# A change to a kernel

A Trainium2 kernel in raw Bass. Each change is traced through the code before it is run; then its result is given, and at the end why.

## The inputs

From the reference program:

~~~python
kernel_name = 'mk_adj_ffn_d2_adj_r2_13e86f'
~~~

The reference program's inputs, by name, type and shape:

~~~text
x: float32 [128, 128, 128]
adj: int32 [128, 128]
L0_gnn_W: float32 [128, 128]
L0_gnn_a: float32 [256, 1]
L0_ffn_gamma: float32 [128]
L0_ffn_beta: float32 [128]
L0_ffn_Wr: float32 [128, 8]
L0_ffn_br: float32 [8]
L0_ffn_W1: float32 [8, 128, 256]
L0_ffn_b1: float32 [8, 256]
L0_ffn_W2: float32 [8, 256, 128]
L0_ffn_b2: float32 [8, 128]
L1_gnn_W: float32 [128, 128]
L1_gnn_a: float32 [256, 1]
L1_ffn_router_w: float32 [32, 128]
L1_ffn_router_b: float32 [32]
L1_ffn_W1: float32 [32, 128, 32]
L1_ffn_b1: float32 [32, 32]
L1_ffn_W2: float32 [32, 32, 128]
L1_ffn_b2: float32 [32, 128]
~~~

## The kernel

This version passes the check below. Parts that the changes do not touch are left out, as marked.

~~~python
from contextlib import ExitStack
import concourse.bass as bass
from concourse import mybir
F32 = mybir.dt.float32
BF16 = mybir.dt.bfloat16
I32 = mybir.dt.int32
U32 = mybir.dt.uint32
ALU = mybir.AluOpType
ACT = mybir.ActivationFunctionType
AX = mybir.AxisListType
P = 128
NGRAPH = 128
G = 4
T = G * P
NG = NGRAPH // G
NTOK = NGRAPH * P
E0, H0 = 8, 256
E1, H1 = 32, 32
EPS = 1e-5
SLOPE = (0.2, 0.01)
MASKED = -(2.0 ** 100)
REGION = NTOK + 2 * P
NB = (E0 * (E0 - 1) // 2, E1)
NTILE = (NTOK // P + NB[0] - 1, NTOK // P + NB[1])
QUADS = NTILE[1] // 4
DUMMY = (NB[0] // 2 * REGION, NB[1] // 2 * REGION)
ROW = 132
WLO, WHI, RS, ID = 128, 129, 130, 131
NOWHERE = 1 << 20
EW = H0 + 2
PW = 2 * EW
VW = H1 + 1 + P
NX, NS, ND = 7, 10, 4
BATCH = ([(0, 2), (2, 2)] + [(4 * b, 4) for b in range(1, NG // 4 - 1)] + [(NG - 4, 2), (NG - 2, 2)],
         [(2 * b, 2) for b in range(NG // 2)])
ORDER = [(l * NG + g, k) for l in range(2) for g, k in BATCH[l]]
OF_GROUP = {g + d: b for b, (g, k) in enumerate(ORDER) for d in range(k)}
LAST = {g + k - 1: b for b, (g, k) in enumerate(ORDER)}
def parts(b):
    g, k = ORDER[b]
    i = g % NG + k - 1 + 6
    if k < 4:
        return i, i, i, i + 1
    return (i, i + 1, i + 2, i + 3) if i < NG - 1 else (i, i + 1, i + 1, i + 2)
PART = [[{parts(b)[p]: b for b in range(len(ORDER)) if ORDER[b][0] // NG == l} for p in range(4)] for l in range(2)]
RB = 4 * G
LOGITS = (T - G * E0, T - G * E1)
def program(nc, x, adj, W_0, a_0, gamma, beta, Wr, br, W1_0, b1_0, W2_0, b2_0,
            W_1, a_1, rw, rb, W1_1, b1_1, W2_1, b2_1, out):
    with ExitStack() as ctx:
        def sb(name, shape, dt=F32):
            return ctx.enter_context(nc.sbuf_tensor(name, shape, dt))
        sems = {}
        def sem(name):
            if name not in sems:
                sems[name] = ctx.enter_context(nc.semaphore(name))
            return sems[name]
        def after(eng, name, n, per=1, k=None):
            if n >= 0:
                eng.wait_ge(sem(name), per * n + (per if k is None else k))
        bank = [ctx.enter_context(nc.psum_tensor(f"bank{i}", [P, T], F32)) for i in range(8)]
        TP, XP, HB, SM = bank[0], bank[1], bank[4], bank[7]
        SB, AB = bank[2:4], bank[5:7]
        xs0 = nc.dram_tensor("xs0", [DUMMY[0] + P, ROW], F32, kind="Internal").ap()
        xs1 = nc.dram_tensor("xs1", [DUMMY[1] + P, ROW], F32, kind="Internal").ap()
        xs = (xs0, xs1)
        x2d = nc.dram_tensor("x2d", [NTOK, P], F32, kind="Internal").ap()
        vpd = nc.dram_tensor("vpd", [E1 * P, VW], F32, kind="Internal").ap()
        wpd = nc.dram_tensor("wpd", [NB[0] * P, PW], F32, kind="Internal").ap()
# ... lines 70 to 74 left out
        below = sb("below", [P, P], BF16)
        sel96 = sb("sel96", [96, P], BF16)
        cmat = sb("cmat", [P, P])
        eps = sb("eps", [P, 2, 2 * G])
        neghalf = sb("neghalf", [P, 2 * G])
        mask = [sb(f"mask{l}", [P, P], BF16) for l in range(2)]
        wraw = [sb(f"wraw{l}", [P, P + 2]) for l in range(2)]
        wcat = [sb(f"wcat{l}", [P, P]) for l in range(2)]
# ... lines 83 to 104 left out
        iota = sb("iota", [P, E1 + 1])
# ... lines 106 to 113 left out
        xb = [sb(f"xb{s}", [P, G, P]) for s in range(NX)]
        xs_ = sb("xs_", [P, G, P])
        xT = sb("xT", [P, T])
        x1T = sb("x1T", [P, T])
        st = {k: sb(f"st{k}", [P, G, 6]) for k in "AC"}
        mv = sb("mv", [P, 2, G, 2])
        ve = sb("ve", [P, 2 * G])
        rstd = [sb(f"rstd{s}", [P, 2 * G]) for s in range(2)]
        hg = [sb(f"hg{s}", [P, T]) for s in range(3)]
        nmax = sb("nmax", [P, G])
        nm = sb("nm", [P, G])
        p1 = sb("p1", [P, G, P])
        p2 = sb("p2", [P, G, P])
        pm = sb("pm", [P, G, P])
        pt = sb("pt", [P, T])
        rsum = sb("rsum", [P, G])
        rinv = [sb(f"rinv{s}", [P, G]) for s in range(3)]
# ... lines 131 to 133 left out
        stag = [sb(f"stag{s}", [P, G, ROW]) for s in range(NS)]
# ... lines 135 to 138 left out
        ma = sb("ma", [P, RB])
        mb = sb("mb", [P, RB])
        k1 = sb("k1", [P, RB])
        k2 = sb("k2", [P, RB])
        sd = sb("sd", [P, RB])
        hd = sb("hd", [P, RB])
        th = sb("th", [P, RB])
        ka = sb("ka", [P, RB])
        kb = sb("kb", [P, RB])
        kc = sb("kc", [P, RB])
        pid = sb("pid", [P, RB])
        oh = sb("oh", [P, RB * NB[0]], BF16)
        base = [sb(f"base{s}", [P, E1]) for s in range(2)]
# ... lines 152 to 176 left out
        with ExitStack() as early:
            def raw(name, shape, dt=F32):
                return early.enter_context(nc.sbuf_tensor(name, shape, dt))
# ... lines 180 to 189 left out
        NXI, NW, NO = 16, 6, 8
        with ExitStack() as first_mixture:
            def fm(name, shape):
                return first_mixture.enter_context(nc.sbuf_tensor(name, shape, F32))
# ... lines 194 to 200 left out
        TX = [bank[0][:, 0:P], bank[1][:, 0:P]]
        HID = [bank[2][:, :].rearrange("p (j s) -> p j s", j=4), bank[3][:, :].rearrange("p (j s) -> p j s", j=4)]
        YB = [bank[4][:, 0:2 * P], bank[5][:, 0:2 * P]]
        NXQ, NOQ, NVQ = 8, 4, 5
# ... lines 205 to 209 left out
        TQ, HQ, YQ = bank[0], bank[1:3], bank[3:5]
        def numbers(engine, ap, top):
            return nc.values_load_multi_w_load_instructions(
                ap, engines=[engine], min_val=0, max_val=top,
                skip_runtime_bounds_check_because="the table is made from counts of rows")[1]
        def column(engine, l, k, t, top):
            n = min(8, NTILE[l] - t)
            return numbers(engine, tab[l][2 * k + t // P:2 * k + t // P + 1, t % P:t % P + n], top)
        def g4(t):
            return t[:, :].rearrange("p (g f) -> p g f", g=G)
# ... lines 220 to 222 left out
            def const(name, dst_, src):
                sp.dma_start(dst_, src).then_inc(sem(name), 16)
            def load(n):
                l, g = divmod(n, NG)
                after(sp, "x1", n - NX)
                sp.dma_start(xb[n % NX][:, :, :], xg[l][g]).then_inc(sem(f"x_in{n % NX}"), 16)
            def fills(l, half):
                sp.wait_ge(sem("fill_row"), l + 1)
                for r in numbers(mybir.EngineType.SP, filli[l][0:1, 16 * half:min(16 * half + 16, NB[l])], DUMMY[l] - P):
                    sp.dma_start(xs[l][bass.ds(r, P), :], pad[:, :]).then_inc(sem(f"filled{l}"), 16)
            def scattered(l):
                for s in range(NS):
                    uses = sum(1 for n in range((l + 1) * NG) if n % NS == s)
                    sp.wait_ge(sem(f"scattered{s}"), 16 * G * uses)
                sp.wait_ge(sem(f"filled{l}"), 16 * (NB[l] + 1))
# ... lines 238 to 314 left out
        def _(pool):
            pool.memset(ident[:, :], 0.0).then_inc(sem("zeroed"), 1)
            pool.wait_ge(sem("zeroed"), 1)
            pool.affine_select(out=ident[:, :], in_=ident[:, :], compare_op=ALU.not_equal, fill=1.0, base=0,
                               pattern=[[-1, P]], channel_multiplier=1).then_inc(sem("ident"), 1)
            pool.memset(neghalf[:, :], -0.5)
            pool.memset(eps[:, :, 0:G], EPS)
            pool.memset(eps[:, 0, G:], EPS * EPS / (1.0 + EPS))
            pool.memset(eps[:, 1, G:], EPS)
            pool.iota(revi[:, :], pattern=[[-1, E1]], base=E1, channel_multiplier=0)
            pool.iota(iotai[:, :], pattern=[[1, E1 + 1]], base=0, channel_multiplier=0)
            pool.iota(tcoli[:, :], pattern=[[P, 2]], base=0, channel_multiplier=1)
            pool.iota(regi[:, :], pattern=[[REGION, E1 // 2]], base=0, channel_multiplier=0).then_inc(sem("iotas"), 1)
            pool.memset(vt[:, :, :], 0.0).then_inc(sem("vt_zero"), 1)
            pool.memset(onesb[:, :], 1.0).then_inc(sem("onesb"), 1)
# ... lines 330 to 332 left out
                               pattern=[[1, P]], channel_multiplier=-1)
            pool.wait_ge(sem("pad"), 1)
            pool.memset(pad[:, ID:ID + 1].bitcast(I32), NOWHERE).then_inc(sem("pad"), 1)
            def spreads(l, i):
                n = l * NG + i
                e = l * (NG + 5) + i
                c = slice(0 if i < NG else G, 2 * G if i >= 5 else G)
                if i < NG:
                    after(pool, "momentsA", n)
                    after(pool, "xn_g", n - 2)
                if i >= 5:
                    after(pool, "momentsC", n - 5)
                    after(pool, "rstdC", n - 6)
                after(pool, "rstd", e - 1)
                pool.tensor_tensor(ve[:, c], mv[:, :, :, :].rearrange("p k g v -> p (k g) v")[:, c, 1],
                                   eps[:, l, c], ALU.add).then_inc(sem("var_eps"), 1)
                after(pool, "var_eps", e)
                pool.tensor_tensor(rstd[e % 2][:, c], ve[:, c], neghalf[:, c], ALU.pow).then_inc(sem("rstd"), 1)
                if i >= 5:
                    m = n - 5
                    s = m % NS
                    if m >= NS:
                        pool.wait_ge(sem(f"scattered{s}"), 16 * G * (m // NS))
                    after(pool, "rstd", e)
                    pool.tensor_copy(stag[s][:, :, RS], rstd[e % 2][:, G:]).then_inc(sem("rstdC"), 1)
                    pool.iota(stag[s][:, :, ID].bitcast(I32), pattern=[[P, G]], base=T * (i - 5),
                              channel_multiplier=1).then_inc(sem("ids"), 1)
            def scatter(n, half):
                l, g = divmod(n, NG)
                s, b = n % NS, OF_GROUP[n]
                after(pool, "dst", b)
                after(pool, "ids", n)
                for q in (2 * half, 2 * half + 1):
                    c = (n - ORDER[b][0]) * G + q
                    pool.indirect_dma_start(out=xs[l], out_offset=bass.IndirectOffsetOnAxis(ap=dst[b % ND][:, c:c + 1], axis=0),
                                            in_=stag[s][:, q, :], in_offset=None).then_inc(sem(f"scattered{s}"), 16)
            def graph_layer(l):
                leave = {}
                step = 0
                for g, k in BATCH[l]:
                    for d in range(k):
                        step = max(step + 1, parts(OF_GROUP[l * NG + g])[3])
                        leave[step] = g + d
                for i in range(max(leave) + 1):
                    if i < NG + 5:
                        spreads(l, i)
                    if i in leave:
                        scatter(l * NG + leave[i], 0)
                        scatter(l * NG + leave[i], 1)
            graph_layer(0)
            for t in range(NTILE[0]):
                after(pool, "ob", t)
# ... lines 385 to 396 left out
        def _(dve):
            links = [0]
            def link(op):
                op.then_inc(sem("link"), 1)
                links[0] += 1
                dve.wait_ge(sem("link"), links[0])
            def stats(k, n, src):
                l, g = divmod(n, NG)
                if k == "A":
                    after(dve, "var_eps", l * (NG + 5) + g - 1)
                elif n:
                    after(dve, "var_eps", l * (NG + 5) + g + 4 if g else NG + 4)
                for q in range(G):
                    last = dve.bn_stats(st[k][:, q, :], src[:, q, 0:P])
                link(last)
                for q in range(G):
                    last = dve.bn_aggr(mv[:, "AC".index(k), q, :], st[k][:, q, :])
                last.then_inc(sem(f"moments{k}"), 1)
# ... lines 415 to 434 left out
            def routing_weights(part):
                if part == 0:
                    dve.wait_ge(sem("route_in"), 16 * 6)
                    link(dve.tensor_scalar(gk[:, :], gcol[:, :], (1.0 + EPS) ** -0.5, None, ALU.mult))
                    dve.tensor_scalar(wrg[:, :], wr_sb[:, :], gk[:, 0:1], None, ALU.mult).then_inc(sem("gk"), 1)
                elif part == 1:
                    dve.wait_ge(sem("rwT_ps"), 1)
                    dve.tensor_copy(rwT[:, :], SM[:, 0:E1]).then_inc(sem("rwT"), 1)
                else:
                    dve.wait_ge(sem("wrc_ps"), 1)
                    dve.tensor_copy(wrc[0][:, :], SM[:, 0:E0])
                    dve.tensor_copy(wrc[1][:, :], SM[:, E0:E0 + E1])
                    dve.tensor_tensor(cl[0][:, :], SM[:, E0 + E1:E0 + E1 + E0], brrow[:, :], ALU.add).then_inc(sem("wrc"), 1)
# ... lines 448 to 453 left out
                dve.wait_ge(sem("iotas"), 1)
# ... lines 455 to 466 left out
            def second_bias(part):
                v = b2s[:, :, 0:P]
                def e8(t, lo, hi):
                    return t[lo:hi, :].rearrange("p (e d) -> p e d", e=E0)
                if part == 0:
                    dve.wait_ge(sem("b2_in"), 16)
                    link(dve.tensor_scalar(b2r[:, :], b2raw[:, :], -1.0, None, ALU.add))
                    link(dve.tensor_copy(b2h[:, :], b2r[:, :]))
                elif part == 1:
                    dve.tensor_copy(v[0:32, :, :], e8(b2h, 0, 32))
                    link(dve.tensor_tensor(b2raw[:, :], b2r[:, :], b2h[:, :], ALU.subtract))
                elif part == 2:
                    link(dve.tensor_copy(b2h[:, :], b2raw[:, :]))
                    dve.tensor_copy(v[32:64, :, :], e8(b2h, 32, 64))
                else:
                    link(dve.tensor_tensor(b2r[:, :], b2raw[:, :], b2h[:, :], ALU.subtract))
                    dve.tensor_copy(v[64:96, :, :], e8(b2r, 64, 96)).then_inc(sem("b2s"), 1)
            def expert_weights(part):
# ... lines 485 to 491 left out
                elif part == 1:
                    dve.wait_ge(sem("b1_ps"), 1)
                    dve.tensor_tensor(b1t[:, :], AB[1][0:E0 * 2, 0:P], b1row[:, :], ALU.add).then_inc(sem("b1t"), 1)
                else:
                    dve.wait_ge(sem("b1_ps"), 2)
                    dve.tensor_copy(w1c[:, :, H0:EW], AB[1][:, P:P + E0 * 2].rearrange("p (e c) -> p e c", e=E0)).then_inc(sem("w1c"), 1)
            def weights(n):
                after(dve, "exps", n)
                after(dve, "pt_ps", n - 1)
                after(dve, "er", n - 3)
                for q in range(G):
                    last = dve.scalar_tensor_tensor(pm[:, q, :], p1[:, q, :], 0.0, p2[:, q, :], ALU.max, ALU.max,
                                                    accum_out=rsum[:, q:q + 1])
                last.then_inc(sem("pm"), 1)
                after(dve, "pm", n)
                dve.reciprocal(rinv[n % 3][:, :], rsum[:, :]).then_inc(sem("rinv"), 1)
            def residual(n):
                l = n // NG
                after(dve, "er", n)
                if n >= NS:
                    dve.wait_ge(sem(f"scattered{n % NS}"), 16 * G * (n // NS))
                to = stag[n % NS][:, :, 0:P]
                if l == 0:
                    link(dve.scalar_tensor_tensor(qq[:, :, :], ee[:, :, :], 1.0, xb[n % NX][:, :, :], ALU.min, ALU.add))
                    dve.tensor_tensor(to, qq[:, :, :], rl[:, :, :], ALU.add).then_inc(sem("x1"), 1)
                else:
                    dve.tensor_tensor(to, xb[n % NX][:, :, :], rl[:, :, :], ALU.add).then_inc(sem("x1"), 1)
            def scores(n):
                l = n // NG
                after(dve, "s_ps", n)
                after(dve, "exps", n - 1)
                link(dve.reduce_max(nmax[:, :], g4(SB[n % 2]), AX.X, negate=True))
                dve.scalar_tensor_tensor(nm[:, :], nmax[:, :], SLOPE[l], nmax[:, :], ALU.mult, ALU.min).then_inc(sem("nm"), 1)
            def ge3(t, k, E):
                return t[:, 0:k * G * E].rearrange("p (g e) -> p g e", e=E)
            def logits(n):
                E = (E0, E1)[n // NG]
                g, k = ORDER[OF_GROUP[n]]
                after(dve, "lg_ps", n)
                after(dve, "rstdC", n)
                o = (n - g) * G
                dve.tensor_tensor(ge3(lgb, k, E)[:, o:o + G, :], SM[:, LOGITS[n // NG]:LOGITS[n // NG] + G * E].rearrange("p (g e) -> p g e", g=G),
                                  stag[n % NS][:, :, RS:RS + 1].broadcast_to([P, G, E]), ALU.mult).then_inc(sem("lg"), 1)
            def wide(c, k, E):
                return c[:, 0:k * G].unsqueeze(2).broadcast_to([P, k * G, E])
            def rows(t, k, E):
                return t[:, 0:E].unsqueeze(1).broadcast_to([P, k * G, E])
            def best(src, k, E, r, m, key):
                a, c = ge3(la, k, E), ge3(lk, k, E)
                link(dve.reduce_max(m[:, 0:k * G], src, AX.X))
                link(dve.tensor_tensor(a, src, wide(m, k, E), ALU.is_ge))
                link(dve.tensor_tensor(c, a, rows(r, k, E), ALU.mult))
                link(dve.reduce_max(key[:, 0:k * G], c, AX.X))
            def first0(b, k):
                E = E0
                L = ge3(lg, k, E)
                link(dve.tensor_tensor(L, ge3(lgb, k, E), rows(cl[0], k, E), ALU.add))
                best(L, k, E, rev[0], ma, k1)
            def second0(b, k):
                E = E0
                L = ge3(lg, k, E)
                link(dve.tensor_tensor(ge3(la, k, E), rows(rev[0], k, E), wide(k1, k, E), ALU.is_equal))
                link(dve.scalar_tensor_tensor(L, ge3(la, k, E), -1e38, L, ALU.mult, ALU.add))
                best(L, k, E, rev[0], mb, k2)
            def pair0(b, k):
                w = k * G
                dve.tensor_tensor(ka[:, 0:w], k1[:, 0:w], k2[:, 0:w], ALU.max)
                dve.tensor_tensor(kb[:, 0:w], k1[:, 0:w], k2[:, 0:w], ALU.min)
                dve.tensor_tensor(sd[:, 0:w], k1[:, 0:w], k2[:, 0:w], ALU.is_gt)
                after(dve, "th", b - 1)
                link(dve.tensor_tensor(hd[:, 0:w], ma[:, 0:w], mb[:, 0:w], ALU.subtract))
                dve.scalar_tensor_tensor(hd[:, 0:w], sd[:, 0:w], 0.5, hd[:, 0:w], ALU.subtract, ALU.mult).then_inc(sem("hd"), 1)
                link(dve.tensor_scalar(kc[:, 0:w], ka[:, 0:w], -0.5, 1.5, ALU.mult, ALU.add))
                link(dve.tensor_tensor(kc[:, 0:w], kc[:, 0:w], ka[:, 0:w], ALU.mult))
                link(dve.scalar_tensor_tensor(pid[:, 0:w], kc[:, 0:w], NB[0] - 1.0, kb[:, 0:w], ALU.add, ALU.subtract))
                after(dve, "rank_ps", b - 1)
                dve.tensor_tensor(ge3(oh, k, NB[0]), rows(iota, k, NB[0]), wide(pid, k, NB[0]), ALU.is_equal).then_inc(sem("oh"), 1)
            def route1(b, k):
                E = E1
                link(dve.tensor_tensor(ge3(lg, k, E), ge3(lgb, k, E), rows(cl[1], k, E), ALU.add))
                best(ge3(lg, k, E), k, E, rev[1], ma, k1)
                after(dve, "rank_ps", b - 1)
                dve.tensor_tensor(ge3(oh, k, E), rows(rev[1], k, E), wide(k1, k, E), ALU.is_equal).then_inc(sem("oh"), 1)
            def places(b):
                g, k = ORDER[b]
                l, w = g // NG, k * G
                B = NB[l]
                after(dve, "rank_ps", b)
                r = SM[:, 0:(w + 1) * B].rearrange("p (g e) -> p g e", e=B)
                old, new = base[b % 2], base[(b + 1) % 2]
                dve.tensor_tensor(new[:, 0:B], old[:, 0:B], r[:, w, :], ALU.add).then_inc(sem("base"), 1)
                dve.tensor_tensor(ge3(pos, k, B), r[:, 0:w, :], old[:, 0:B].unsqueeze(1).broadcast_to([P, w, B]),
                                  ALU.add).then_inc(sem("ranks_read"), 1)
                if l == 0:
                    after(dve, "th", b)
                    for h in range(k):
                        s = (g + h) % NS
                        t = th[:, h * G:(h + 1) * G]
                        dve.tensor_scalar(stag[s][:, :, WLO], t, 0.5, 0.5, ALU.mult, ALU.add)
                        dve.tensor_scalar(stag[s][:, :, WHI], t, -0.5, 0.5, ALU.mult, ALU.add)
                after(dve, "ranks_read", b)
                link(dve.tensor_tensor(ge3(posoh, k, B), ge3(pos, k, B), ge3(oh, k, B), ALU.mult))
                if b >= ND:
                    for m in range(ORDER[b - ND][0], sum(ORDER[b - ND])):
                        dve.wait_ge(sem(f"scattered{m % NS}"), 16 * G * (m // NS + 1))
                with nc.allow_low_precision(reason="row numbers are whole and below 2**24"):
                    dve.reduce_sum(dst[b % ND][:, 0:w], ge3(posoh, k, B), AX.X,
                                   apply_absolute_value=True).then_inc(sem("dst"), 1)
                after(dve, "base", b)
            def tile_table(l):
                B = NB[l]
# ... lines 603 to 651 left out
            def graph_layer(l):
                at = 0 if l == 0 else len(BATCH[0])
                for i in range(NG + 8):
                    n = l * NG + i
                    if l == 0 and 1 <= i <= 4:
                        if i <= 3:
                            routing_weights(i - 1)
                            expert_weights(i - 1)
                        if i == 1:
                            tables()
                    if i == 1:
                        dve.tensor_copy(base[at % 2][:, 0:NB[l]],
                                        first[l][:, :, :].rearrange("p a b -> p (a b)")).then_inc(sem("base0"), 1)
                        after(dve, "base0", l)
                    if 0 < n and i < NG:
                        dve.wait_ge(sem(f"x_in{n % NX}"), 16 * (n // NX + 1))
                        stats("A", n, xb[n % NX])
                    if l == 0 and 1 <= i <= 4:
                        second_bias(i - 1)
                    if i in PART[l][3]:
                        places(PART[l][3][i])
                    if 0 <= i - 6 < NG:
                        logits(n - 6)
                        if n - 6 in LAST:
                            after(dve, "lg", n - 6)
                    if l == 0:
                        for p, part in enumerate((first0, second0, pair0)):
                            if i in PART[0][p]:
                                b = PART[0][p][i]
                                part(b, ORDER[b][1])
                    elif i in PART[1][0]:
                        b = PART[1][0][i]
                        route1(b, ORDER[b][1])
                    if 0 <= i - 1 < NG:
                        scores(n - 1)
                    if 0 <= i - 2 < NG:
                        weights(n - 2)
                    if 0 <= i - 4 < NG:
                        residual(n - 4)
                        after(dve, "x1", n - 4)
                        stats("C", n - 4, stag[(n - 4) % NS])
                tile_table(l)
            graph_layer(0)
            def scaled(t):
                dve.wait_ge(sem(f"xi_in{t % NXI}"), 16 * (t // NXI + 1))
                after(dve, "xn_ps", t - 2)
                dve.tensor_scalar(xn[t % 2][:, :], xi[t % NXI][:, 0:P], xi[t % NXI][:, RS:RS + 1], None,
                                  ALU.mult).then_inc(sem("xn"), 1)
# ... lines 700 to 719 left out
            for i in range(QUADS + 2):
# ... lines 721 to 727 left out
                if j >= 0:
# ... lines 729 to 731 left out
                    dve.scalar_tensor_tensor(oq[j % NOQ][:, :, :], YQ[j % 2][:, :].rearrange("p (g f) -> p g f", g=G), 0.0, xq[j % NXQ][:, :, 0:P], ALU.max,
                                             ALU.add).then_inc(sem("oq"), 1)
        @block.scalar
        def _(act):
            act.wait_ge(sem("ident"), 1)
            act.activation(identb[:, :], ident[:, :], ACT.Copy).then_inc(sem("identb"), 1)
            def spare(k):
                after(act, "spare_ps", k)
                if k < 4:
                    act.activation(w1c[:, 2 * k:2 * k + 2, 0:H0], HB[:, :].rearrange("p (e h) -> p e h", e=2),
                                   ACT.Copy).then_inc(sem("spare"), 1)
                else:
                    act.wait_ge(sem("v2_in"), 16 * 3)
                    act.activation(vt[:, (k - 4) * 16:(k - 3) * 16, 0:H1], HB[:, :].rearrange("p (e h) -> p e h", e=16),
                                   ACT.Copy).then_inc(sem("spare"), 1)
            def graph_layer(l):
                for i in range(NG + 8):
                    n = l * NG + i
                    if l == 0 and 3 <= i < 9:
                        spare(i - 3)
                    if 0 <= i - 1 < NG:
                        after(act, "tx_ps", n - 1)
                        after(act, "s_ps", n - 2)
                        act.activation(xT[:, :], TP[:, :], ACT.Copy).then_inc(sem("xT"), 1)
                    if l == 0 and i - 1 in PART[0][2]:
                        b = PART[0][2][i - 1]
                        after(act, "hd", b)
                        act.activation(th[:, 0:ORDER[b][1] * G], hd[:, 0:ORDER[b][1] * G], ACT.Tanh).then_inc(sem("th"), 1)
                    if 0 <= i - 2 < NG:
                        m = n - 2
                        after(act, "nm", m)
                        after(act, "pm", m - 1)
                        S = g4(SB[m % 2])
                        for q in range(G):
                            act.activation(p1[:, q, :], S[:, q, :], ACT.Exp, bias=nm[:, q:q + 1])
                            last = act.activation(p2[:, q, :], S[:, q, :], ACT.Exp, bias=nm[:, q:q + 1], scale=SLOPE[l])
                        last.then_inc(sem("exps"), 1)
                    if 0 <= i - 4 < NG:
                        m = n - 4
                        after(act, "att_ps", m)
                        after(act, "rinv", m)
                        after(act, "x1", m - 1)
                        for q in range(G):
                            z = AB[m % 2][:, q * P:(q + 1) * P]
                            if l == 0:
                                act.activation(ee[:, q, :], z, ACT.Exp, scale=rinv[m % 3][:, q:q + 1])
                            last = act.activation(rl[:, q, :], z, ACT.Relu, scale=rinv[m % 3][:, q:q + 1])
                        last.then_inc(sem("er"), 1)
                    if 0 <= i - 5 < NG:
                        after(act, "x1_ps", n - 5)
                        after(act, "lg_ps", n - 6)
                        act.activation(x1T[:, :], XP[:, :], ACT.Copy).then_inc(sem("x1T"), 1)
                    if i < NG:
                        act.wait_ge(sem(f"x_in{n % NX}"), 16 * (n // NX + 1))
                        after(act, "rstd", l * (NG + 5) + i)
                        after(act, "tx_ps", n - 1)
                        for q in range(G):
                            last = act.activation(xs_[:, q, :], xb[n % NX][:, q, :], ACT.Copy, scale=rstd[(l * (NG + 5) + i) % 2][:, q:q + 1])
                        last.then_inc(sem("xn_g"), 1)
                    if 0 <= i - 1 < NG:
                        m = n - 1
                        after(act, "h_ps", m)
                        after(act, "att_ps", m - 3)
                        act.activation(hg[m % 3][:, :], HB[:, :], ACT.Copy).then_inc(sem("hg"), 1)
                    if 0 <= i - 2 < NG:
                        after(act, "pt_ps", n - 2)
                        after(act, "att_ps", n - 3)
                        act.activation(pt[:, :], XP[:, :], ACT.Copy).then_inc(sem("pt"), 1)
            def fills(l):
                act.wait_ge(sem("fill_row"), l + 1)
                for r in numbers(mybir.EngineType.Activation, filli[l][0:1, 16:NB[l]], DUMMY[l] - P):
                    act.dma_start(xs[l][bass.ds(r, P), :], pad[:, :]).then_inc(sem(f"filled{l}"), 16)
# ... lines 804 to 809 left out
                    c = (j // 2) * EW + H0 + j % 2
                    last = act.activation(hT[t % 2][:, j, :], HID[t % 2][:, j, :], ACT.Gelu, bias=wt[t % NW][:, c:c + 1])
                last.then_inc(sem("gelu"), 1)
            graph_layer(1)
            fills(1)
            for i in range(QUADS + 1):
                j = i
# ... lines 817 to 829 left out
        def _(pe):
# ... lines 831 to 836 left out
            def routing_weights(part):
                if part == 0:
                    pe.wait_ge(sem("route_in"), 16 * 6)
                    pe.transpose(SM[:, 0:E1], rw_row[:, :], ident[0:E1, 0:E1]).then_inc(sem("rwT_ps"), 1)
                    return
                pe.wait_ge(sem("gk"), 1)
                pe.wait_ge(sem("rwT"), 1)
                pe.matmul(SM[:, 0:E0], cmat[:, :], wrg[:, :], start=True, stop=False, skip_group_check=True)
                pe.matmul(SM[:, E0:E0 + E1], cmat[:, :], rwT[:, :], start=False, stop=False, skip_group_check=True)
                pe.matmul(SM[:, E0 + E1:E0 + E1 + E0], bcol[:, 0:1].broadcast_to([P, P]), wr_sb[:, :], start=False, stop=True,
                          skip_group_check=True).then_inc(sem("wrc_ps"), 1)
            def first_bias(part):
                if part == 0:
                    pe.wait_ge(sem("w1_in"), 16 * 2)
                    pe.wait_ge(sem("bdiag"), 1)
                    for k in range(E0 * 2):
                        last = pe.matmul(AB[1][0:E0 * 2, 0:P], bdiag[:, k, :], w1raw[:, k * P:(k + 1) * P], start=(k == 0),
                                         stop=(k == E0 * 2 - 1))
                    last.then_inc(sem("b1_ps"), 1)
                else:
                    pe.wait_ge(sem("b1t"), 1)
                    pe.transpose(AB[1][:, P:P + E0 * 2], b1t[:, :], ident[0:E0 * 2, 0:E0 * 2]).then_inc(sem("b1_ps"), 1)
            def spare(k):
                if k < 4:
                    pe.wait_ge(sem("w1g"), 1)
                    pe.matmul(HB[:, :], cmat[:, :], w1g[:, k * T:(k + 1) * T], start=True, stop=True).then_inc(sem("spare_ps"), 1)
                else:
                    pe.wait_ge(sem("v_in"), 16)
                    pe.matmul(HB[:, :], cmat[:, :], v1raw[:, (k - 4) * T:(k - 3) * T], start=True,
                              stop=True).then_inc(sem("spare_ps"), 1)
            def turn(to, src, done):
                for q in range(G):
                    last = pe.transpose(to[:, q * P:(q + 1) * P], src[:, q, 0:P], ident[:, :])
                last.then_inc(sem(done), 1)
            def graph_layer(l):
                E = (E0, E1)[l]
                B = NB[l]
                for i in range(NG + 8):
                    n = l * NG + i
                    if 0 <= i - 1 < NG:
# ... lines 877 to 886 left out
                            last = pe.matmul(HB[:, c], xT[:, c], wcat[l][:, :], start=(q == 0), stop=(q == G - 1),
                                             skip_group_check=True)
                        last.then_inc(sem("h_ps"), 1)
                        after(pe, "exps", m - 2)
                        S = SB[m % 2]
                        pe.matmul(g4(S), identb[:, :], mask[l][:, :].unsqueeze(1).broadcast_to([P, G, P]), start=True,
                                  stop=False, skip_group_check=True)
# ... lines 894 to 897 left out
                                  skip_group_check=True).then_inc(sem("s_ps"), 1)
# ... lines 899 to 934 left out
                                             start=False, stop=(q == w - 1), skip_group_check=True)
                        last.then_inc(sem("rank_ps"), 1)
                    if 0 <= i - 2 < NG:
                        after(pe, "pm", n - 2)
                        after(pe, "x1T", min(n - 5, l * NG + NG - 1) if i >= 5 else l * NG - 1)
                        turn(XP, pm, "pt_ps")
                    if i < NG:
                        after(pe, "xn_g", n)
                        after(pe, "xT", n - 1)
# ... lines 944 to 1016 left out
_INS = ["x", "adj", "L0_gnn_W", "L0_gnn_a", "L0_ffn_gamma", "L0_ffn_beta", "L0_ffn_Wr", "L0_ffn_br", "L0_ffn_W1",
        "L0_ffn_b1", "L0_ffn_W2", "L0_ffn_b2", "L1_gnn_W", "L1_gnn_a", "L1_ffn_router_w", "L1_ffn_router_b",
        "L1_ffn_W1", "L1_ffn_b1", "L1_ffn_W2", "L1_ffn_b2"]
def kernel(**inputs):
# ... lines 1021 to 1025 left out
    for name in _INS:
        a = np.ascontiguousarray(inputs[name])
        arrays[f"in_{name}"] = a
        args.append(nc.dram_tensor(f"in_{name}", a.shape, mybir.dt.from_np(a.dtype), kind="ExternalInput").ap())
    o = nc.dram_tensor("out", [NGRAPH, P, P], F32, kind="ExternalOutput").ap()
# ... lines 1031 to 1034 left out
~~~

## The check

Each version is built for the chip and then run in the instruction-level simulator with its race detector on. The run must end, and the outputs must be finite and agree with the reference within bounds. A version can fail by a data race, a semaphore race, a deadlock, NaN or inf, wrong values, a read of memory that it has not written, or a refusal by the build. The simulator fills memory that was never written with NaN and refuses most reads of bytes that still belong to an earlier tile. The race detector takes semaphore waits and drains, with what follows from them, as order. Queue order serves between TensorE's matmuls and transposes, except in the row-tile case below; on another engine it does not order a compute instruction's write after an earlier compute instruction's read, whatever the distance. It also counts as data races, when nothing orders them, two engines on one PSUM bank and 32-partition quadrant, reads included; two matmuls from different row tiles of one tiling mode into one bank and quadrant; and two Pool instructions in which different Q7 cores both read or both write the same 16 partitions, the cores being counted from each operand's start partition. A wait on an engine's compute instruction covers its earlier compute instructions. Most reads of SBUF or PSUM bytes last written under another tensor's name are refused, padding included.

## Change 1, to the kernel above

~~~diff
--- before.py
+++ after.py
@@ -75,8 +75,7 @@
         below = sb("below", [P, P], BF16)
         sel96 = sb("sel96", [96, P], BF16)
         cmat = sb("cmat", [P, P])
-        eps = sb("eps", [P, 2, 2 * G])
-        neghalf = sb("neghalf", [P, 2 * G])
+        eps = sb("eps", [P, 2])
         mask = [sb(f"mask{l}", [P, P], BF16) for l in range(2)]
         wraw = [sb(f"wraw{l}", [P, P + 2]) for l in range(2)]
         wcat = [sb(f"wcat{l}", [P, P]) for l in range(2)]
@@ -117,14 +116,13 @@
         x1T = sb("x1T", [P, T])
         st = {k: sb(f"st{k}", [P, G, 6]) for k in "AC"}
         mv = sb("mv", [P, 2, G, 2])
-        ve = sb("ve", [P, 2 * G])
-        rstd = [sb(f"rstd{s}", [P, 2 * G]) for s in range(2)]
+        lv = sb("lv", [P, 2, G])
+        rstd = [sb(f"rstd{s}", [P, G]) for s in range(2)]
         hg = [sb(f"hg{s}", [P, T]) for s in range(3)]
-        nmax = sb("nmax", [P, G])
         nm = sb("nm", [P, G])
-        p1 = sb("p1", [P, G, P])
-        p2 = sb("p2", [P, G, P])
-        pm = sb("pm", [P, G, P])
+        sc = sb("sc", [P, G, P])
+        lr = sb("lr", [P, G, P])
+        pw = sb("pw", [P, G, P])
         pt = sb("pt", [P, T])
         rsum = sb("rsum", [P, G])
         rinv = [sb(f"rinv{s}", [P, G]) for s in range(3)]
@@ -142,7 +140,9 @@
         k2 = sb("k2", [P, RB])
         sd = sb("sd", [P, RB])
         hd = sb("hd", [P, RB])
-        th = sb("th", [P, RB])
+        eg = sb("eg", [P, RB])
+        ga = sb("ga", [P, RB])
+        gb = sb("gb", [P, RB])
         ka = sb("ka", [P, RB])
         kb = sb("kb", [P, RB])
         kc = sb("kc", [P, RB])
@@ -317,10 +317,8 @@
             pool.wait_ge(sem("zeroed"), 1)
             pool.affine_select(out=ident[:, :], in_=ident[:, :], compare_op=ALU.not_equal, fill=1.0, base=0,
                                pattern=[[-1, P]], channel_multiplier=1).then_inc(sem("ident"), 1)
-            pool.memset(neghalf[:, :], -0.5)
-            pool.memset(eps[:, :, 0:G], EPS)
-            pool.memset(eps[:, 0, G:], EPS * EPS / (1.0 + EPS))
-            pool.memset(eps[:, 1, G:], EPS)
+            pool.memset(eps[:, 0:1], EPS)
+            pool.memset(eps[:, 1:2], EPS * EPS / (1.0 + EPS))
             pool.iota(revi[:, :], pattern=[[-1, E1]], base=E1, channel_multiplier=0)
             pool.iota(iotai[:, :], pattern=[[1, E1 + 1]], base=0, channel_multiplier=0)
             pool.iota(tcoli[:, :], pattern=[[P, 2]], base=0, channel_multiplier=1)
@@ -333,35 +331,23 @@
                                pattern=[[1, P]], channel_multiplier=-1)
             pool.wait_ge(sem("pad"), 1)
             pool.memset(pad[:, ID:ID + 1].bitcast(I32), NOWHERE).then_inc(sem("pad"), 1)
-            def spreads(l, i):
-                n = l * NG + i
-                e = l * (NG + 5) + i
-                c = slice(0 if i < NG else G, 2 * G if i >= 5 else G)
-                if i < NG:
-                    after(pool, "momentsA", n)
-                    after(pool, "xn_g", n - 2)
-                if i >= 5:
-                    after(pool, "momentsC", n - 5)
-                    after(pool, "rstdC", n - 6)
-                after(pool, "rstd", e - 1)
-                pool.tensor_tensor(ve[:, c], mv[:, :, :, :].rearrange("p k g v -> p (k g) v")[:, c, 1],
-                                   eps[:, l, c], ALU.add).then_inc(sem("var_eps"), 1)
-                after(pool, "var_eps", e)
-                pool.tensor_tensor(rstd[e % 2][:, c], ve[:, c], neghalf[:, c], ALU.pow).then_inc(sem("rstd"), 1)
-                if i >= 5:
-                    m = n - 5
-                    s = m % NS
-                    if m >= NS:
-                        pool.wait_ge(sem(f"scattered{s}"), 16 * G * (m // NS))
-                    after(pool, "rstd", e)
-                    pool.tensor_copy(stag[s][:, :, RS], rstd[e % 2][:, G:]).then_inc(sem("rstdC"), 1)
-                    pool.iota(stag[s][:, :, ID].bitcast(I32), pattern=[[P, G]], base=T * (i - 5),
-                              channel_multiplier=1).then_inc(sem("ids"), 1)
+            def scaled(n):
+                pool.wait_ge(sem(f"x_in{n % NX}"), 16 * (n // NX + 1))
+                after(pool, "rstdA", n)
+                after(pool, "tx_ps", n - 1)
+                pool.tensor_tensor(xs_[:, :, :], xb[n % NX][:, :, :], rstd[n % 2][:, :].unsqueeze(2).broadcast_to([P, G, P]),
+                                   ALU.mult).then_inc(sem("xn_g"), 1)
+            def identities(n):
+                if n >= NS:
+                    pool.wait_ge(sem(f"scattered{n % NS}"), 16 * G * (n // NS))
+                pool.iota(stag[n % NS][:, :, ID].bitcast(I32), pattern=[[P, G]], base=T * (n % NG),
+                          channel_multiplier=1).then_inc(sem("ids"), 1)
             def scatter(n, half):
                 l, g = divmod(n, NG)
                 s, b = n % NS, OF_GROUP[n]
                 after(pool, "dst", b)
                 after(pool, "ids", n)
+                after(pool, "rstdC", n)
                 for q in (2 * half, 2 * half + 1):
                     c = (n - ORDER[b][0]) * G + q
                     pool.indirect_dma_start(out=xs[l], out_offset=bass.IndirectOffsetOnAxis(ap=dst[b % ND][:, c:c + 1], axis=0),
@@ -374,10 +360,13 @@
                         step = max(step + 1, parts(OF_GROUP[l * NG + g])[3])
                         leave[step] = g + d
                 for i in range(max(leave) + 1):
-                    if i < NG + 5:
-                        spreads(l, i)
+                    if 5 <= i < NG + 5:
+                        identities(l * NG + i - 5)
                     if i in leave:
                         scatter(l * NG + leave[i], 0)
+                    if i < NG:
+                        scaled(l * NG + i)
+                    if i in leave:
                         scatter(l * NG + leave[i], 1)
             graph_layer(0)
             for t in range(NTILE[0]):
@@ -402,10 +391,7 @@
                 dve.wait_ge(sem("link"), links[0])
             def stats(k, n, src):
                 l, g = divmod(n, NG)
-                if k == "A":
-                    after(dve, "var_eps", l * (NG + 5) + g - 1)
-                elif n:
-                    after(dve, "var_eps", l * (NG + 5) + g + 4 if g else NG + 4)
+                after(dve, f"log{k}", n - 1)
                 for q in range(G):
                     last = dve.bn_stats(st[k][:, q, :], src[:, q, 0:P])
                 link(last)
@@ -495,15 +481,9 @@
                 else:
                     dve.wait_ge(sem("b1_ps"), 2)
                     dve.tensor_copy(w1c[:, :, H0:EW], AB[1][:, P:P + E0 * 2].rearrange("p (e c) -> p e c", e=E0)).then_inc(sem("w1c"), 1)
-            def weights(n):
+            def inverse_sums(n):
                 after(dve, "exps", n)
-                after(dve, "pt_ps", n - 1)
                 after(dve, "er", n - 3)
-                for q in range(G):
-                    last = dve.scalar_tensor_tensor(pm[:, q, :], p1[:, q, :], 0.0, p2[:, q, :], ALU.max, ALU.max,
-                                                    accum_out=rsum[:, q:q + 1])
-                last.then_inc(sem("pm"), 1)
-                after(dve, "pm", n)
                 dve.reciprocal(rinv[n % 3][:, :], rsum[:, :]).then_inc(sem("rinv"), 1)
             def residual(n):
                 l = n // NG
@@ -517,11 +497,10 @@
                 else:
                     dve.tensor_tensor(to, xb[n % NX][:, :, :], rl[:, :, :], ALU.add).then_inc(sem("x1"), 1)
             def scores(n):
-                l = n // NG
-                after(dve, "s_ps", n)
+                after(dve, "s_copy", n)
                 after(dve, "exps", n - 1)
-                link(dve.reduce_max(nmax[:, :], g4(SB[n % 2]), AX.X, negate=True))
-                dve.scalar_tensor_tensor(nm[:, :], nmax[:, :], SLOPE[l], nmax[:, :], ALU.mult, ALU.min).then_inc(sem("nm"), 1)
+                link(dve.scalar_tensor_tensor(lr[:, :, :], g4(SB[n % 2]), SLOPE[n // NG], sc[:, :, :], ALU.mult, ALU.max))
+                dve.reduce_max(nm[:, :], lr[:, :, :], AX.X, negate=True).then_inc(sem("nm"), 1)
             def ge3(t, k, E):
                 return t[:, 0:k * G * E].rearrange("p (g e) -> p g e", e=E)
             def logits(n):
@@ -555,12 +534,11 @@
                 best(L, k, E, rev[0], mb, k2)
             def pair0(b, k):
                 w = k * G
-                dve.tensor_tensor(ka[:, 0:w], k1[:, 0:w], k2[:, 0:w], ALU.max)
+                after(dve, "eg", b - 1)
+                dve.tensor_tensor(hd[:, 0:w], mb[:, 0:w], ma[:, 0:w], ALU.subtract).then_inc(sem("hd"), 1)
                 dve.tensor_tensor(kb[:, 0:w], k1[:, 0:w], k2[:, 0:w], ALU.min)
                 dve.tensor_tensor(sd[:, 0:w], k1[:, 0:w], k2[:, 0:w], ALU.is_gt)
-                after(dve, "th", b - 1)
-                link(dve.tensor_tensor(hd[:, 0:w], ma[:, 0:w], mb[:, 0:w], ALU.subtract))
-                dve.scalar_tensor_tensor(hd[:, 0:w], sd[:, 0:w], 0.5, hd[:, 0:w], ALU.subtract, ALU.mult).then_inc(sem("hd"), 1)
+                link(dve.tensor_tensor(ka[:, 0:w], k1[:, 0:w], k2[:, 0:w], ALU.max))
                 link(dve.tensor_scalar(kc[:, 0:w], ka[:, 0:w], -0.5, 1.5, ALU.mult, ALU.add))
                 link(dve.tensor_tensor(kc[:, 0:w], kc[:, 0:w], ka[:, 0:w], ALU.mult))
                 link(dve.scalar_tensor_tensor(pid[:, 0:w], kc[:, 0:w], NB[0] - 1.0, kb[:, 0:w], ALU.add, ALU.subtract))
@@ -583,12 +561,16 @@
                 dve.tensor_tensor(ge3(pos, k, B), r[:, 0:w, :], old[:, 0:B].unsqueeze(1).broadcast_to([P, w, B]),
                                   ALU.add).then_inc(sem("ranks_read"), 1)
                 if l == 0:
-                    after(dve, "th", b)
+                    after(dve, "eg", b)
+                    link(dve.tensor_scalar(ga[:, 0:w], eg[:, 0:w], 1.0, None, ALU.add))
+                    link(dve.reciprocal(gb[:, 0:w], ga[:, 0:w]))
+                    link(dve.scalar_tensor_tensor(ga[:, 0:w], eg[:, 0:w], 1.0, gb[:, 0:w], ALU.subtract, ALU.mult))
+                    link(dve.scalar_tensor_tensor(gb[:, 0:w], sd[:, 0:w], 0.5, ga[:, 0:w], ALU.subtract, ALU.mult))
                     for h in range(k):
                         s = (g + h) % NS
-                        t = th[:, h * G:(h + 1) * G]
-                        dve.tensor_scalar(stag[s][:, :, WLO], t, 0.5, 0.5, ALU.mult, ALU.add)
-                        dve.tensor_scalar(stag[s][:, :, WHI], t, -0.5, 0.5, ALU.mult, ALU.add)
+                        t = gb[:, h * G:(h + 1) * G]
+                        dve.tensor_scalar(stag[s][:, :, WLO], t, -1.0, 0.5, ALU.mult, ALU.add)
+                        dve.tensor_scalar(stag[s][:, :, WHI], t, 0.5, None, ALU.add)
                 after(dve, "ranks_read", b)
                 link(dve.tensor_tensor(ge3(posoh, k, B), ge3(pos, k, B), ge3(oh, k, B), ALU.mult))
                 if b >= ND:
@@ -653,6 +635,9 @@
                 at = 0 if l == 0 else len(BATCH[0])
                 for i in range(NG + 8):
                     n = l * NG + i
+                    if 0 < n and i < NG:
+                        dve.wait_ge(sem(f"x_in{n % NX}"), 16 * (n // NX + 1))
+                        stats("A", n, xb[n % NX])
                     if l == 0 and 1 <= i <= 4:
                         if i <= 3:
                             routing_weights(i - 1)
@@ -663,9 +648,6 @@
                         dve.tensor_copy(base[at % 2][:, 0:NB[l]],
                                         first[l][:, :, :].rearrange("p a b -> p (a b)")).then_inc(sem("base0"), 1)
                         after(dve, "base0", l)
-                    if 0 < n and i < NG:
-                        dve.wait_ge(sem(f"x_in{n % NX}"), 16 * (n // NX + 1))
-                        stats("A", n, xb[n % NX])
                     if l == 0 and 1 <= i <= 4:
                         second_bias(i - 1)
                     if i in PART[l][3]:
@@ -682,10 +664,10 @@
                     elif i in PART[1][0]:
                         b = PART[1][0][i]
                         route1(b, ORDER[b][1])
+                    if 0 <= i - 2 < NG:
+                        inverse_sums(n - 2)
                     if 0 <= i - 1 < NG:
                         scores(n - 1)
-                    if 0 <= i - 2 < NG:
-                        weights(n - 2)
                     if 0 <= i - 4 < NG:
                         residual(n - 4)
                         after(dve, "x1", n - 4)
@@ -733,6 +715,7 @@
                                              ALU.add).then_inc(sem("oq"), 1)
         @block.scalar
         def _(act):
+            act.preload_act_table_set("natural_log_exp_and_others")
             act.wait_ge(sem("ident"), 1)
             act.activation(identb[:, :], ident[:, :], ACT.Copy).then_inc(sem("identb"), 1)
             def spare(k):
@@ -756,16 +739,36 @@
                     if l == 0 and i - 1 in PART[0][2]:
                         b = PART[0][2][i - 1]
                         after(act, "hd", b)
-                        act.activation(th[:, 0:ORDER[b][1] * G], hd[:, 0:ORDER[b][1] * G], ACT.Tanh).then_inc(sem("th"), 1)
+                        act.activation(eg[:, 0:ORDER[b][1] * G], hd[:, 0:ORDER[b][1] * G], ACT.Exp).then_inc(sem("eg"), 1)
                     if 0 <= i - 2 < NG:
                         m = n - 2
                         after(act, "nm", m)
-                        after(act, "pm", m - 1)
-                        S = g4(SB[m % 2])
+                        after(act, "pt_ps", m - 1)
+                        after(act, "rinv", m - 1)
                         for q in range(G):
-                            act.activation(p1[:, q, :], S[:, q, :], ACT.Exp, bias=nm[:, q:q + 1])
-                            last = act.activation(p2[:, q, :], S[:, q, :], ACT.Exp, bias=nm[:, q:q + 1], scale=SLOPE[l])
+                            last = act.activation(pw[:, q, :], lr[:, q, :], ACT.Exp, bias=nm[:, q:q + 1], accum_out=rsum[:, q:q + 1])
                         last.then_inc(sem("exps"), 1)
+                    if i < NG:
+                        after(act, "momentsA", n)
+                        if n == 0:
+                            act.wait_ge(sem("iotas"), 1)
+                        after(act, "rstdA", n - 1)
+                        act.activation(lv[:, 0, :], mv[:, 0, :, 1], ACT.Ln, bias=eps[:, 0:1]).then_inc(sem("logA"), 1)
+                    if 0 <= i - 5 < NG:
+                        after(act, "momentsC", n - 5)
+                        after(act, "rstdC", n - 6)
+                        act.activation(lv[:, 1, :], mv[:, 1, :, 1], ACT.Ln, bias=eps[:, 1 - l:2 - l]).then_inc(sem("logC"), 1)
+                    if i < NG:
+                        after(act, "logA", n)
+                        after(act, "xn_g", n - 2)
+                        act.activation(rstd[n % 2][:, :], lv[:, 0, :], ACT.Exp, scale=-0.5).then_inc(sem("rstdA"), 1)
+                    if 0 <= i - 5 < NG:
+                        after(act, "logC", n - 5)
+                        act.activation(stag[(n - 5) % NS][:, :, RS], lv[:, 1, :], ACT.Exp, scale=-0.5).then_inc(sem("rstdC"), 1)
+                    if 0 <= i - 1 < NG:
+                        after(act, "s_ps", n - 1)
+                        after(act, "nm", n - 2)
+                        act.activation(sc[:, :, :], g4(SB[(n - 1) % 2]), ACT.Copy).then_inc(sem("s_copy"), 1)
                     if 0 <= i - 4 < NG:
                         m = n - 4
                         after(act, "att_ps", m)
@@ -781,13 +784,6 @@
                         after(act, "x1_ps", n - 5)
                         after(act, "lg_ps", n - 6)
                         act.activation(x1T[:, :], XP[:, :], ACT.Copy).then_inc(sem("x1T"), 1)
-                    if i < NG:
-                        act.wait_ge(sem(f"x_in{n % NX}"), 16 * (n // NX + 1))
-                        after(act, "rstd", l * (NG + 5) + i)
-                        after(act, "tx_ps", n - 1)
-                        for q in range(G):
-                            last = act.activation(xs_[:, q, :], xb[n % NX][:, q, :], ACT.Copy, scale=rstd[(l * (NG + 5) + i) % 2][:, q:q + 1])
-                        last.then_inc(sem("xn_g"), 1)
                     if 0 <= i - 1 < NG:
                         m = n - 1
                         after(act, "h_ps", m)
@@ -810,6 +806,7 @@
                     c = (j // 2) * EW + H0 + j % 2
                     last = act.activation(hT[t % 2][:, j, :], HID[t % 2][:, j, :], ACT.Gelu, bias=wt[t % NW][:, c:c + 1])
                 last.then_inc(sem("gelu"), 1)
+            act.preload_act_table_set("natural_log_exp_and_others")
             graph_layer(1)
             fills(1)
             for i in range(QUADS + 1):
@@ -887,7 +884,7 @@
                             last = pe.matmul(HB[:, c], xT[:, c], wcat[l][:, :], start=(q == 0), stop=(q == G - 1),
                                              skip_group_check=True)
                         last.then_inc(sem("h_ps"), 1)
-                        after(pe, "exps", m - 2)
+                        after(pe, "nm", m - 2)
                         S = SB[m % 2]
                         pe.matmul(g4(S), identb[:, :], mask[l][:, :].unsqueeze(1).broadcast_to([P, G, P]), start=True,
                                   stop=False, skip_group_check=True)
@@ -935,9 +932,9 @@
                                              start=False, stop=(q == w - 1), skip_group_check=True)
                         last.then_inc(sem("rank_ps"), 1)
                     if 0 <= i - 2 < NG:
-                        after(pe, "pm", n - 2)
+                        after(pe, "exps", n - 2)
                         after(pe, "x1T", min(n - 5, l * NG + NG - 1) if i >= 5 else l * NG - 1)
-                        turn(XP, pm, "pt_ps")
+                        turn(XP, pw, "pt_ps")
                     if i < NG:
                         after(pe, "xn_g", n)
                         after(pe, "xT", n - 1)
~~~

### Trace

1. Hunks, in order.
 - `eps` becomes [P, 2]; `neghalf` goes.
 - `ve` becomes `lv` [P,2,G] and `rstd` halves. `nmax`, `p1`, `p2`, `pm` become `sc`, `lr`, `pw`. `th` becomes `eg`, `ga`, `gb`.
 - Pool: two memsets of `eps`. `spreads` is replaced by `scaled` (writes `xs_`, increments `xn_g`) and `identities`. `scatter` also waits on `rstdC`, and `scaled` sits between its halves.
 - DVE: `stats` waits on `logA`/`logC`. `weights` shrinks to `inverse_sums`. `scores` reads `SB` and `sc`. `pair0` and `places` get new gate arithmetic. `stats("A")` moves to the top of the step, and `inverse_sums` goes before `scores`.
 - ACT: table preloads, Ln/Exp for rstd, a copy of `SB` into `sc`, one Exp with `accum_out`; the scaling of `xs_` leaves.
 - PE: `SB` is guarded by `nm`, the transpose reads `pw`.

2. Space. The three [P,G,P] buffers are swapped one for one. The rest loses 56 (`eps`), 32 (`neghalf`), 32 (`rstd`) and 16 (`nmax`) bytes and gains 128 (two more 64-byte gate buffers), so by raw size nothing grows.

3. `eps`: are bytes written before ACT reads them? The Pool memsets precede the iota carrying `iotas`, and ACT does `act.wait_ge(sem("iotas"), 1)` at n = 0, which covers earlier Pool work. Values: stats C in layer 0 uses `eps[:, 1:2]` = EPS²/(1+EPS), in layer 1 `eps[:, 0:1]` = EPS, equal to the old table. exp(-0.5·ln(v+eps)) equals the old `pow`.

4. `mv`, `lv`, `rstd`. ACT reads `mv` after `momentsA`; DVE rewrites it only after `after(dve, f"log{k}", n - 1)`. That wait also orders `st`, since `logA` follows the `bn_aggr` increment. `lv[:, 0]` is rewritten after `rstdA` n-1, `lv[:, 1]` after `rstdC` n-6, each following the reading Exp. Each Exp waits on its own log semaphore. `rstd[n % 2]` is rewritten after `xn_g` n-2, the Pool read of that slot. Layer 1 at n = 32 uses the same continuing counts.

5. `stag` column RS. The old Pool copy waited on `scattered`; the ACT Exp has no such wait. Is it racing the DMA that reads the old slot? For n = 10, slot 0: `residual(10)` has `dve.wait_ge(sem(f"scattered{n % NS}"), 64)`, then `x1`, then stats C gives `momentsC`, which ACT awaits before Ln and Exp. The old scatter is therefore complete. DVE's read of RS in `logits(0)` is earlier than that `momentsC` on DVE, hence covered. The new scatter waits on `rstdC`. `identities` kept its own wait.

6. `xs_` and `xb`. Pool writes `xs_` after `tx_ps` n-1; PE waits on `xn_g`. `xb[n % 7]` is reloaded after `x1` n-7, which descends from `er`, `att_ps`, `tx_ps` and `xn_g` of that group, so the Pool read is done. Both operands are in SBUF, legal for Pool.

7. Scores. ACT copies `SB` to `sc` after `s_ps` and after `nm` of the previous group, the last reader of `sc`. DVE waits on `s_copy`, so the two engines never read the bank together, and `scalar_tensor_tensor` has only one PSUM input (the Trainium skill, PSUM page, allows at most one). The `link` precedes `reduce_max`. PE rewrites `SB[m % 2]` after `nm` m-2: both readers are finished by then. The mixture's later use of banks 2 and 3 goes through `xn`, a later DVE instruction, so it is after `nm` 31.
   `lr` and `nm` are rewritten after `exps` n-1. Algebra: max(slope·s, s) minus its row maximum; a masked entry is about -slope·2^100, whose Exp is 0.

8. `pw`, `rsum`, `rinv`. `pw` is rewritten after `pt_ps` m-1, `rsum` after `rinv` m-1; DVE reads `rsum` after `exps` n. `rinv[n % 3]` waits on `er` n-3. PE waits on `exps` n-2 before the transpose. Every row is written by `accum_out` before its first read.

9. Gate. hd = mb - ma = -d, eg = exp(-d), ga = (eg-1)/(eg+1) = -tanh(d/2), gb = (sd-0.5)·ga. With sd = 1, WLO = 0.5 + 0.5·tanh(d/2), as before; WHI is its complement. `sd` must now survive from `pair0(b)` to `places(b)`. Batch 0 pairs at step 7 and places at 8; batch 2 at 15 and 16; group 24's batch at 34 and 35; group 28's pair is also at 35, but `places` comes first in the step. `link` orders the rewrite. `hd` waits on `eg` b-1. `eg` b is rewritten only after `hd` b, issued after `places(b-1)`, whose links waited. `ka`, now linked last, covers `kb` and `sd`.

10. Deadlock around DVE and ACT, step i. ACT's `exps` needs `nm` i-2 and `rinv` i-3, both from DVE step i-1. Ln A needs `momentsA` i, now at the top of DVE step i; Ln C needs `momentsC` i-5 from DVE step i-1. `s_copy` i-1 needs `s_ps` i-1. DVE's `inverse_sums(i-2)` needs `exps` of ACT step i, `scores(i-1)` needs `s_copy` of ACT step i, in that same order. `logits(i-6)` needs `rstdC` from ACT step i-1. No cycle appears. The matmuls behind `s_ps` are partly left out; the wait of `xT` on `s_ps` n-2 points to `xT` as their operand, not `hg`, which ACT copies later in the step.

11. Deadlock around Pool. At step i `scatter` precedes `scaled(i)`, so `xn_g` i now waits on `dst` from `places` in DVE step i. `places` needs `rank_ps` and `eg`. PE's `rank_ps` is printed before `after(pe, "xn_g", n)` in a step, and `eg` is near the head of ACT step i, after `xT` i-1, fed by `scaled(i-1)`. For batch 2, step 16: nothing needed for `dst` uses `xn_g` 16. In the middle, `residual(n)` at step n+4 needs scatter n-10, issued at Pool step n+2 for four-group batches. The last layer-0 batch places at 38, within the 40 steps.

12. Tables. The preload names the set with exp and ln; Relu and Copy are fillers in every set per the Trainium skill's ScalarE page. The builder's handling of the call is not shown and is not counted against it.

13. Weighing: no step leaves a fault. The riskiest new access is ACT's write of `stag[...][:, :, RS]` without a scatter wait, closed by `residual`'s `scattered` wait carried through `momentsC` and `logC`. The next is the Pool ordering of step 11. Remaining doubt lies in the omitted PE lines and in accuracy of Ln/Exp near routing ties. The forecast is a pass.

Verdict before the run: it passes the check (chance of passing: 83 in 100).

### Result

The version passed the check. It also gave the right result on a Trainium2 chip.

## Why change 1 passed

A near version failed with a data race:

~~~text
RaceCondition: Single-core race (core 0)
READ(ka) without proper synchronization with prior op WRITE(ka) which is DVE instruction #193, but this READ is only synchronized with DVE instructions through #192.
Prior Instruction I-8349 : DVE TensorTensor wait:S[link]>=44 out=[dt.float32@ka_set:[[16, 128], [1, 8]]] in=[dt.float32@k1_set:[[16, 128], [1, 8]], dt.float32@k2_set:[[16, 128], [1, 8]]] op=AluOpType.max 
[cut]
~~~

From that version to this one:

~~~diff
--- before.py
+++ after.py
@@ -535,9 +535,9 @@
             def pair0(b, k):
                 w = k * G
-                dve.tensor_tensor(ka[:, 0:w], k1[:, 0:w], k2[:, 0:w], ALU.max)
+                after(dve, "eg", b - 1)
+                dve.tensor_tensor(hd[:, 0:w], mb[:, 0:w], ma[:, 0:w], ALU.subtract).then_inc(sem("hd"), 1)
                 dve.tensor_tensor(kb[:, 0:w], k1[:, 0:w], k2[:, 0:w], ALU.min)
                 dve.tensor_tensor(sd[:, 0:w], k1[:, 0:w], k2[:, 0:w], ALU.is_gt)
-                after(dve, "eg", b - 1)
-                dve.tensor_tensor(hd[:, 0:w], mb[:, 0:w], ma[:, 0:w], ALU.subtract).then_inc(sem("hd"), 1)
+                link(dve.tensor_tensor(ka[:, 0:w], k1[:, 0:w], k2[:, 0:w], ALU.max))
                 link(dve.tensor_scalar(kc[:, 0:w], ka[:, 0:w], -0.5, 1.5, ALU.mult, ALU.add))
                 link(dve.tensor_tensor(kc[:, 0:w], kc[:, 0:w], ka[:, 0:w], ALU.mult))
~~~

The change rewrites `pair0`, and that is where it could most easily have broken. The next reader of `ka` is `link(dve.tensor_scalar(kc[:, 0:w], ka[:, 0:w], -0.5, 1.5, ...))`. In the version that passes, the write of `ka` stands last of its group and is itself linked: `link(dve.tensor_tensor(ka[:, 0:w], k1[:, 0:w], k2[:, 0:w], ALU.max))`. DVE therefore waits on `link` for that very instruction before it issues the reader, and since a wait covers the engine's earlier instructions, `kb` and `sd` are covered too.

In the near version `ka`, `kb` and `sd` come first without an increment, and the following `hd` increments only `hd`, on which DVE does not wait. No wait that covers the `ka` write then stands between it and the `kc` instruction: `after(dve, "eg", b - 1)` does nothing for b = 0 and otherwise waits only for ACT's Exp of the previous batch. The message names this pair: `READ(ka)` against the `WRITE(ka)` of I-8349, a DVE max of `k1` and `k2`, synchronized only through #192 while the write is #193. In the kernel before the change, the link on the first `hd` subtraction gave this cover.

The rule is the check's: on DVE, order comes from waits and drains, not from the queue. The Trainium skill's VectorE page agrees that a same-engine read after write is not safe by issue order alone.

The trace in hindsight. The forecast was right. Step 9 decided it, with "`ka`, now linked last, covers `kb` and `sd`", the very line that the near version lacks. Step 13 ranked the `stag` RS write as riskiest instead, which is a ranking and not a false statement. Step 2's sums recount: 56, 32, 32 and 16 bytes lost, 128 gained. Steps 7, 10 and 11 touched partly left-out PE lines: the operands of the `s_ps` matmuls and the producers of `rank_ps` were inferred. The pass settles the deadlock doubt and the accuracy doubt for the check, and the reported correct result does so for that chip run.

To carry over. When a rewrite of a same-engine DVE chain drops or moves a linked instruction, check that a wait or an explicit drain covering each remaining unlinked write still stands before its first reader; an increment that the engine awaits neither itself nor through another engine's later increment gives no order.
